# A change to a kernel

A Trainium2 kernel in raw Bass. Each change is traced through the code before it is run; then its result is given, and at the end why.

## The inputs

From the reference program:

~~~python
kernel_name = 'mk_vit_tower_cls_d1_tok_img512_r4_04ffef'
~~~

The reference program's inputs, by name, type and shape:

~~~text
x: float32 [64, 2, 104, 104]
cls_tok: float32 [1, 1, 128]
L0_tok_gamma: float32 [10, 104, 104]
L0_tok_beta: float32 [10, 104, 104]
L0_tok_W: float32 [128, 10, 8, 8]
L0_tok_b: float32 [128]
L0_attn_x_mark_enc: float32 [32, 128, 4]
L0_attn_x_dec: float32 [32, 64, 128]
L0_attn_x_mark_dec: float32 [32, 64, 4]
L0_attn_edge_index: int32 [2, 1024]
L0_attn_W1: float32 [1, 4]
L0_attn_b1: float32 [4]
L0_attn_W2: float32 [4, 4]
L0_attn_b2: float32 [4]
L0_attn_Wp: float32 [128, 640]
L0_attn_bp: float32 [128]
L0_ffn_ln_g: float32 [128]
L0_ffn_ln_b: float32 [128]
L0_ffn_Wq: float32 [128, 128]
L0_ffn_Wk: float32 [128, 128]
L0_ffn_Wv: float32 [128, 128]
L0_ffn_Wo: float32 [128, 128]
L0_ffn_qn_g: float32 [64]
L0_ffn_kn_g: float32 [64]
L0_ffn_gate_W: float32 [128, 8]
L0_ffn_gate_b: float32 [8]
L0_ffn_W1: float32 [8, 128, 512]
L0_ffn_b1: float32 [8, 512]
L0_ffn_W2: float32 [8, 512, 128]
L0_ffn_b2: float32 [8, 128]
~~~

## The kernel

This version passes the check below. Parts that the changes do not touch are left out, as marked.

~~~python
from contextlib import ExitStack
import concourse.bass as bass
from concourse import mybir
F32 = mybir.dt.float32
F16 = mybir.dt.float16
I32 = mybir.dt.int32
ALU = mybir.AluOpType
ACT = mybir.ActivationFunctionType
AX = mybir.AxisListType
B, C, S = 64, 2, 104
HP, PATCH = 4, 8
NP = S // PATCH
FRAME = S + 2 * HP
NG1 = FRAME // PATCH
SHIFTS = 5
D = 128
TOK = NP * NP + 1
NB = 4
G = B // NB
T = NB * TOK
TH = T // 2
QC = TOK // 2
TILES = T // QC
H, DH = 2, 64
E, FF = 8, 512
CH = FF // D
SLOTS = E * CH
GATE_PARTS = ((0, 1), (1, 4), (4, E))
LAG = 3
NHID, NPART = 3, 4
EPS_TOK, EPS_LN, EPS_L2 = 1e-7, 1e-5, 1e-12
EDGES = 1024
EK = EDGES // 128
STAGE = E * FF // 2
AREA = 23800
LN2_SLOTS = {"hx": 3, "hx_lo": 3}
GATE_SLOTS = {"turn": 1, "turned": 0}
QK_SLOTS = {"q": 7, "k": 9, "sums": 15, "root0": 15, "root1": 15, "root2": 17, "kn": 22}
EARLY_SLOTS = {"fix0": 7, "fix1": 7, "fix2": 8, "fix3": 8, "tok_hi": 10, "mean": 13, "dev": 13, "sq": 14,
               "var": 17, "root0": 17, "root1": 19, "root2": 19, "xn": 23, "xn_lo": 24, "edges": 27,
               "relu0": 27, "relu1": 28, "relu2": 29, "relu3": 30}
RSQRT_SEED = 0x5F3759DF
W_ROW = 8
MASKED = -1e30
COUNT = C * SHIFTS * S * S
KP = C * PATCH * PATCH
R1, R0 = 4, 3
COL_B1, COL_TB, COL_BP, COL_LNG, COL_LNB, COL_CLS, COL_QN, COL_KN = 0, 32, 33, 34, 35, 36, 37, 38
PACK_A = {"gamma": SHIFTS * NP * NP, "conv_w": SHIFTS * D}
PACK_B = {"beta": SHIFTS * NP * NP, "cols": 39, "scal": 28, "wp": 5 * D, "wv_t": D, "wo": D,
          "wqk": 2 * D, "gate_w": E, "gate_b": E, "b2": E}
def vit_tower(nc, cells1, cells0, pack_a, pack_b, edge, w1, w2, out):
    with ExitStack() as ctx:
        def sb(name, shape, dt=F32):
            return ctx.enter_context(nc.sbuf_tensor(name, shape, dt))
        def sem(name):
            return ctx.enter_context(nc.semaphore(name))
        bank = [ctx.enter_context(nc.psum_tensor(f"pair{i}", [128, 2, 512], F32)) for i in range(4)]
        hid_ps = bank[0:2]
        eo_ps = bank[2]
        fr_ps = bank[3]
        def flat(pair):
            return pair[:, :, :].rearrange("p b n -> p (b n)")
        def halves(ps):
            return ps[:, :, 0:TH]
        def two(ap):
            return ap.rearrange("p (b n) -> p b n", b=2)
        ht = sb("ht", [128, B * TOK])
# ... lines 69 to 83 left out
        area = sb("area", [128, AREA])
        stage_all = sb("stage_sb", [128, STAGE])
        ident = sb("ident", [128, 128])
# ... lines 87 to 109 left out
        root_in, root, root_t = (sb(n, [QC, 6 * TILES]) for n in ("root_in", "root", "root_t"))
        ROOTS = {"qk": slice(0, 4 * TILES), "ln1": slice(4 * TILES, 5 * TILES), "ln2": slice(5 * TILES, 6 * TILES)}
# ... lines 112 to 115 left out
        rs = sb("rs", [QC, NB * 4])
        lg = sb("lg", [QC, TILES * E])
        lge = sb("lge", [QC, TILES * E])
        gts = sb("gts", [QC, TILES * E])
        gm = sb("gm", [QC, TILES * 2])
        gt_t = sb("gt_t", [E, T])
        root_dram = {kind: nc.dram_tensor(f"root_{kind}", (rows, T), F32, kind="Internal").ap()
                     for kind, rows in (("qk", H), ("ln1", 1), ("ln2", 1))}
        gate_dram = nc.dram_tensor("gate_scratch", (E, T), F32, kind="Internal").ap()
        at = [0]
        def take(n, whole=area):
            at[0] += n
            return whole[:, at[0] - n:at[0]]
        N1, N0 = NG1 * B, NP * B
# ... lines 130 to 141 left out
        dev, sq, h1 = take(T), take(T), take(4 * T)
        sqk, fix = h1[:, 0:T], h1[:, T:T + NB * NP * NP]
        xh, qs, kb, sqq = (take(T) for _ in range(4))
# ... lines 145 to 149 left out
        gbc = take(E * T)
        vp = gbc[0:QC, 0:NB * 512]
        probs = gbc[0:QC, NB * 512:NB * (512 + 6 * QC)]
        assert NB * (512 + 6 * QC) <= (E - 1) * T
        tmp = [take(T) for _ in range(2)]
        pt = [take(6 * QC) for _ in range(2)]
        ln_fac, k_fac = take(T), take(T)
        y32, acc = take(T), take(T)
        yh, yl = take(T // 2).bitcast(F16), take(T // 2).bitcast(F16)
        assert at[0] <= AREA, at[0]
        staged = [stage_all[:, :], area[:, w_at:w_at + STAGE], area[:, w_at + STAGE:w_at + 3 * STAGE]]
        consts_ready, pack_a_in, pack_b_in, edge_in = map(sem, ("consts_ready", "pack_a_in", "pack_b_in", "edge_in"))
        row1_in = [sem(f"row1_in{k}") for k in range(R1)]
# ... lines 163 to 166 left out
        whi_done, wlo_done, oh_step = map(sem, ("whi_done", "wlo_done", "oh_step"))
        w_in = [sem(f"w_in{k}") for k in range(3)]
        pe_prep, act_prep, dve_prep, pool_prep = map(sem, ("pe_prep", "act_prep", "dve_prep", "pool_prep"))
        stat_step, act_stat, pe_stat, mul_done = map(sem, ("stat_step", "act_stat", "pe_stat", "mul_done"))
        conv_done, tok_done = map(sem, ("conv_done", "tok_done"))
        mean_ps, dev_ready, sq_ready, var_ps = map(sem, ("mean_ps", "dev_ready", "sq_ready", "var_ps"))
        var_out, root_ready, root_step, root_out, root_cast = (
            {kind: sem(f"{n}_{kind}") for kind in ROOTS}
            for n in ("var_out", "root_ready", "root_step", "root_out", "root_cast"))
        tokh_ready, tokl_ready, xn_ready, xnh_ready, xnl_ready = map(
            sem, ("tokh_ready", "tokl_ready", "xn_ready", "xnh_ready", "xnl_ready"))
        g_ps, h1_ready, gcn_ps, h2_ready = map(sem, ("g_ps", "h1_ready", "gcn_ps", "h2_ready"))
        mean2_ps, dev2_ready, sq2_ready, var2_ps = map(sem, ("mean2_ps", "dev2_ready", "sq2_ready", "var2_ps"))
        hx_ready, hxh_ready, hxl_ready, split_step = map(sem, ("hx_ready", "hxh_ready", "hxl_ready", "split_step"))
        q_ps, q_ready, k_ps, k_ready = map(sem, ("q_ps", "q_ready", "k_ps", "k_ready"))
        ss_ready, ss_ps, kn_ready = map(sem, ("ss_ready", "ss_ps", "kn_ready"))
        vp_ps, vp_ready, score_ps, max_ready = map(sem, ("vp_ps", "vp_ready", "score_ps", "max_ready"))
        nb_ready, exp_ready, rs_ready, p_ready = map(sem, ("nb_ready", "exp_ready", "rs_ready", "p_ready"))
        pt_ps, pt_ready, pv_ps, y_ready = map(sem, ("pt_ps", "pt_ready", "pv_ps", "y_ready"))
        yh_ready, yl_ready = map(sem, ("yh_ready", "yl_ready"))
        logit_ps, lg_step, lge_ready, gate_step = map(sem, ("logit_ps", "lg_step", "lge_ready", "gate_step"))
        gt_ps, gt_ready, gate_out = map(sem, ("gt_ps", "gt_ready", "gate_out"))
# ... lines 189 to 192 left out
        PREP_PE, PREP_ACT, PREP_DVE = 8, 9, 22
        def col(n):
            return cols[:, n:n + 1]
        def tokens(g):
            return two(ht[:, bass.ds(g * T, T)])
        SCORE = H * 3 * QC
        def score_at(h, c):
            return h * 3 * QC + c * QC, (c + 1) * QC
        def score_ps_at(b):
            return hid_ps[b // 2][0:QC, :, (b % 2) * 3 * QC:(b % 2 + 1) * 3 * QC]
        def hi_on_act(slot):
            return slot % CH > 0
        def his(g, slot):
            return g * (SLOTS - E) + len([n for n in range(slot) if hi_on_act(n)])
        def steps_in(slots, slot):
            return [step for step, n in slots.items() if n == slot]
        def conv_ps(p):
            return (fr_ps, eo_ps)[p % 2]
        def order1(a):
            return 2 * a - 1 if a else 0
        def order0(p):
            return 2 * p + 2
        block = ctx.enter_context(nc.Block())
        @block.sync
        def _(sp):
            def load1(a):
                if a >= R1:
                    sp.wait_ge(mul_done, SHIFTS * (a - R1 + 1))
                    sp.wait_ge(xsum_done, order1(a - R1) + 1)
                    sp.wait_ge(xsq_done, order1(a - R1) + 1)
                sp.dma_start(row1[a % R1], cells1[a]).then_inc(row1_in[a % R1], 16)
            def load0(p):
                if p >= R0:
                    sp.wait_ge(mul_done, SHIFTS * (p - R0 + 1))
                    sp.wait_ge(xsum_done, order0(p - R0) + 1)
                    sp.wait_ge(xsq_done, order0(p - R0) + 1)
                sp.dma_start(row0[p % R0], cells0[p]).then_inc(row0_in[p % R0], 16)
            load0(0)
            load1(1)
            load1(0)
            for p in range(1, NP):
                load1(p + 1)
                load0(p)
                if p == 1:
                    sp.dma_start(packs["pack_b"][:, :], pack_b).then_inc(pack_b_in, 16)
                if p == W_ROW:
                    sp.wait_ge(pe_prep, PREP_PE)
                    sp.wait_ge(dve_prep, PREP_DVE)
                    sp.dma_start(staged[0], w1[:, 0:STAGE]).then_inc(w_in[0], 16)
            sp.wait_ge(stat_step, 9)
            sp.dma_start(staged[1], w1[:, STAGE:2 * STAGE]).then_inc(w_in[1], 16)
            def gates(g, later=True):
                sp.wait_ge(gt_ready, g + 1)
                sp.dma_start(gate_dram, gt_t[:, :]).then_inc(gate_out, 16)
                sp.wait_ge(gate_out, 16 * (g + 1))
                if later:
                    sp.wait_ge(tmp_ready, g * E)
                for n, (e0, e1) in enumerate(GATE_PARTS):
                    sp.dma_start(gbc[:, e0 * T:e1 * T], gate_dram[e0:e1, :].rearrange("e t -> (e t)")
                                 .partition_broadcast(128)).then_inc(gate_in[n], 16)
            def store(g):
                sp.wait_ge(acc_step, E * (g + 1))
                sp.dma_start(out[:, bass.ds(g * T, T)], acc).then_inc(out_done, 16)
            def spread(g, kind, later=True):
                rows, dram = (H if kind == "qk" else 1), root_dram[kind]
                first = {"qk": 2 * TILES, "ln1": 4 * TILES, "ln2": 5 * TILES}[kind]
                sp.wait_ge(root_ready[kind], g + 1)
                for h in range(rows):
                    sp.dma_start(dram[h, :].rearrange("(t p) -> p t", p=QC),
                                 root[:, first + h:first + TILES * rows:rows],
                                 allow_slow_non_contiguous=True).then_inc(root_out[kind], 16)
                sp.wait_ge(root_out[kind], 16 * rows * (g + 1))
                if later:
                    sp.wait_ge({"qk": kn_ready, "ln1": hx_ready, "ln2": xn_ready}[kind], g)
                to, fp = (k_fac, DH) if kind == "qk" else (ln_fac, 128)
                for h in range(rows):
                    sp.dma_start(to[h * fp:(h + 1) * fp, :], dram[h, :].partition_broadcast(fp)
                                 ).then_inc(root_cast[kind], 16)
            spread(0, "ln1", later=False)
            sp.dma_start(staged[2], w2).then_inc(w_in[2], 16)
            spread(0, "ln2", later=False)
            spread(0, "qk", later=False)
            spread(1, "ln1")
            spread(1, "ln2")
            gates(0, later=False)
            with sp.Fori(1, G - 1) as g:
                spread(g, "qk")
                spread(g + 1, "ln1")
                store(g - 1)
                spread(g + 1, "ln2")
                gates(g)
            spread(G - 1, "qk")
            store(G - 2)
            gates(G - 1)
            store(G - 1)
            sp.wait_ge(out_done, 16 * G)
        @block.gpsimd
        def _(pool):
            pool.memset(ident[:, :], 0.0).then_inc(pool_prep, 1)
            pool.memset(mask[:, :], 0.0).then_inc(pool_prep, 1)
            pool.memset(head_m[:, :], 0.0).then_inc(pool_prep, 1)
# ... lines 294 to 300 left out
            for h in range(H):
                pool.memset(head_m[h * DH:(h + 1) * DH, h * DH:(h + 1) * DH], 1.0).then_inc(pool_prep, 1)
            pool.wait_ge(pool_prep, 12)
            pool.affine_select(out=ident[:, :], in_=ident[:, :], compare_op=ALU.not_equal, fill=1.0,
# ... lines 305 to 308 left out
            pool.wait_ge(pool_prep, 15)
            pool.tensor_copy(ident16[:, :], ident[:, :]).then_inc(pool_prep, 1)
            pool.wait_ge(pool_prep, 16)
            pool.tensor_copy(identb[:, :], ident[0:QC, 0:QC]).then_inc(consts_ready, 1)
            n = 0
            for p in range(-1, NP):
# ... lines 315 to 338 left out
            def tokens_lo(g):
                pool.wait_ge(tokh_ready, g + 1)
                pool.tensor_tensor(two(part_l), tokens(g), two(part_h), ALU.subtract).then_inc(tokl_ready, 1)
# ... lines 342 to 351 left out
            def weigh(g, later=True, ahead=True):
                for e in range(E):
                    pool.wait_ge(tmp_ready, g * E + e + 1)
                    if e == 0:
                        if later:
                            pool.wait_ge(out_done, 16 * g)
                        pool.tensor_tensor(two(acc), two(tmp[0]), tokens(g), ALU.add).then_inc(acc_step, 1)
                        if ahead:
                            tokens_lo(g + 2)
                    else:
                        pool.wait_ge(acc_step, g * E + e)
                        pool.tensor_tensor(acc, acc, tmp[e % 2], ALU.add).then_inc(acc_step, 1)
# ... lines 364 to 369 left out
        def _(act):
# ... lines 371 to 395 left out
            def squares1(a):
                act.wait_ge(row1_in[a % R1], 16 * (a // R1 + 1))
                if a >= 2:
                    act.wait_ge(sqsum1_done, a - 1)
                nc.scalar.activation(sq1[a % 2], row1[a % R1], ACT.Square).then_inc(xsq_done, 1)
            def squares0(p):
                act.wait_ge(row0_in[p % R0], 16 * (p // R0 + 1))
                if p >= 2:
                    act.wait_ge(sqsum0_done, p - 1)
                nc.scalar.activation(sq0[p % 2], row0[p % R0], ACT.Square).then_inc(xsq_done, 1)
            def tokens_out(p):
                act.wait_ge(conv_done, p + 1)
                dst = ht[:, :].rearrange("p (b t) -> p t b", t=TOK)[:, 1 + p * NP:1 + (p + 1) * NP, :]
                nc.scalar.activation(dst, flat(conv_ps(p))[:, 0:N0].rearrange("p (j b) -> p j b", b=B),
                                     ACT.Copy).then_inc(tok_done, 1)
# ... lines 411 to 423 left out
            def var_evac(g, kind, ready, n, scale, at):
                act.wait_ge(ready, g + 1)
                nc.scalar.activation(root_in[:, ROOTS[kind]], fr_ps[0:QC, 0, 0:n], ACT.Identity,
                                     bias=eps[0:QC, at:at + 1], scale=scale).then_inc(var_out[kind], 1)
            def early(g, step):
                if step == "tok_hi":
                    act.wait_ge(fixed, NB * (g + 1))
                    nc.scalar.activation(two(part_h), tokens(g), ACT.Copy).then_inc(tokh_ready, 1)
                if step == "sq":
                    act.wait_ge(dev_ready, g + 1)
                    nc.scalar.activation(sq, dev, ACT.Square).then_inc(sq_ready, 1)
                if step == "var":
                    var_evac(g, "ln1", var_ps, TILES, 1.0, 1)
                if step[:4] == "relu":
                    c = int(step[4])
                    act.wait_ge(g_ps, g + 1)
                    nc.scalar.activation(two(h1[:, c * T:(c + 1) * T]), halves(fr_ps), ACT.Relu,
                                         bias=scal[:, 4 + c:5 + c], scale=scal[:, c:c + 1]).then_inc(h1_ready, 1)
            def graph(g, step):
                if step == "sq2":
                    act.wait_ge(dev2_ready, g + 1)
                    nc.scalar.activation(sq, dev, ACT.Square).then_inc(sq2_ready, 1)
                if step == "var2":
                    var_evac(g, "ln2", var2_ps, TILES, 1.0 + EPS_LN, 2)
            def queries_keys(g, step):
                if step == "q":
                    act.wait_ge(q_ps, g + 1)
                    nc.scalar.activation(two(sqq), halves(fr_ps), ACT.Square, bias=att_b[:, 0:1]).then_inc(ss_ready, 1)
                    nc.scalar.activation(two(qs), halves(fr_ps), ACT.Identity, bias=att_b[:, 3:4],
                                         scale=gq[:, 1:2]).then_inc(q_ready, 1)
                if step == "k":
                    act.wait_ge(k_ps, g + 1)
                    nc.scalar.activation(two(sqk), halves(fr_ps), ACT.Square, bias=att_b[:, 1:2]).then_inc(ss_ready, 1)
                    nc.scalar.activation(two(kb), halves(fr_ps), ACT.Identity, bias=att_b[:, 1:2]).then_inc(k_ready, 1)
                if step == "sums":
                    var_evac(g, "qk", ss_ps, 4 * TILES, 1.0, 3)
            def values_evac(g, b, later):
                act.wait_ge(vp_ps, g * NB + b + 1)
                if b == 0 and later:
                    act.wait_ge(tmp_ready, g * E - 1)
                nc.scalar.activation(vp[:, b * 512:(b + 1) * 512], hid_ps[b // 2][0:QC, b % 2, :],
                                     ACT.Copy).then_inc(vp_ready, 1)
            def exps(g, b):
                act.wait_ge(nb_ready, g * (NB // 2) + b // 2 + 1)
                for c in range(2):
                    for h in range(H):
                        n = 4 * b + 2 * c + h
                        o0, w = score_at(h, c)
                        nc.scalar.activation(probs[:, b * SCORE + o0:b * SCORE + o0 + w],
                                             score_ps_at(b)[:, h, c * QC:c * QC + w], ACT.Exp,
                                             bias=nbias[:, n:n + 1], scale=rq[:, n:n + 1],
                                             accum_out=sm[:, n:n + 1]).then_inc(exp_ready, 1)
            def y_evac(g, j):
                act.wait_ge(pv_ps, NB * g + 2 * (j + 1))
                nc.scalar.activation(y32[:, j * TH:(j + 1) * TH], hid_ps[0][:, j, 0:TH], ACT.Identity,
                                     bias=att_b[:, 2:3]).then_inc(y_ready, 1)
            def attention(g, later, ahead):
                for b in range(NB):
                    values_evac(g, b, later)
# ... lines 483 to 492 left out
            def experts(g, slot):
                n = g * SLOTS + slot
                act.wait_ge(hid_ps_ready, n + 1)
                if slot >= NHID:
                    act.wait_ge(hlo_ready, n - NHID + 1)
                nc.scalar.activation(two(hid[slot % NHID]), halves(hid_ps[slot % 2]), ACT.Gelu_apprx_tanh,
                                     bias=col(COL_B1 + slot)).then_inc(hid_ready, 1)
                if hi_on_act(slot):
                    if slot >= NPART:
                        act.wait_ge(chunk_used, n - NPART + 1)
                    nc.scalar.activation(two(hh[slot % NPART]), halves(hid_ps[slot % 2]), ACT.Gelu_apprx_tanh,
                                         bias=col(COL_B1 + slot)).then_inc(hhi_act, 1)
            def ffn(g, ahead):
                for slot in range(SLOTS):
                    experts(g, slot)
                    for step in steps_in(LN2_SLOTS, slot):
                        graph(g + 1, step)
                    for step in steps_in(QK_SLOTS, slot):
                        queries_keys(g + 1, step)
                    if ahead:
                        for step in steps_in(EARLY_SLOTS, slot):
                            early(g + 2, step)
# ... lines 515 to 533 left out
        def _(pe):
# ... lines 535 to 574 left out
            def conv(p):
                if p >= 2:
                    pe.wait_ge(tok_done, p - 1)
                for s in range(SHIFTS):
                    pe.wait_ge(mul_done, SHIFTS * p + s + 1)
                    for a, b in ((0, 512), (512, N0)):
                        last = mm(flat(conv_ps(p))[:, a:b], conv_w[:, s * D:(s + 1) * D], xg[p % 2][s][:, a:b],
                                  start=(s == 0), stop=(s == SHIFTS - 1))
                last.then_inc(conv_done, 1)
            for p in range(NP):
                conv(p)
# ... lines 586 to 589 left out
            def both(lhs, rhs, start=True, stop=True):
                for j in range(2):
                    last = mm(fr_ps[:, j, 0:TH], lhs, rhs[:, j, :], start=start, stop=stop)
                return last
            def of_xn(w_hi, w_lo, stop=True):
                both(w_hi, two(part_h), stop=False)
                both(w_hi, two(part_l), start=False, stop=False)
                return both(w_lo, two(part_h), start=False, stop=stop)
            def means(src):
                for t in range(TILES):
                    last = mm(fr_ps[0:QC, 0, t:t + 1], src[:, t * QC:(t + 1) * QC], mean_m[:, 0:1],
                              start=True, stop=True)
                return last
            def early(g, step, later=True):
                if step == "mean":
                    pe.wait_ge(tokl_ready, g + 1)
                    if later:
                        pe.wait_ge(k_ready, g)
                    both(mean_16[:, :], two(part_h), stop=False)
                    both(mean_16[:, :], two(part_l), start=False).then_inc(mean_ps, 1)
                if step == "var":
                    pe.wait_ge(sq_ready, g + 1)
                    if later:
                        pe.wait_ge(var_out["qk"], g)
                    means(sq).then_inc(var_ps, 1)
                if step == "edges":
                    pe.wait_ge(xnl_ready, g + 1)
                    of_xn(adj_h[:, :], adj_l[:, :]).then_inc(g_ps, 1)
            def graph(g, step):
                if step == "plain":
                    pe.wait_ge(h1_ready, 4 * (g + 1))
                    of_xn(plain_h[:, :], plain_l[:, :], stop=False)
                if step in range(4):
                    last = both(gcn_m[:, step * D:(step + 1) * D], two(h1[:, step * T:(step + 1) * T]),
                                start=False, stop=(step == 3))
                    if step == 3:
                        last.then_inc(gcn_ps, 1)
                if step == "mean2":
                    pe.wait_ge(h2_ready, g + 1)
                    both(mean_m[:, :], tokens(g)).then_inc(mean2_ps, 1)
                if step == "var2":
                    pe.wait_ge(sq2_ready, g + 1)
                    means(sq).then_inc(var2_ps, 1)
            def of_hx(c):
                both(wqk_h[:, c:c + D], two(xh_h), stop=False)
                both(wqk_h[:, c:c + D], two(xh_l), start=False, stop=False)
                return both(wqk_l[:, c:c + D], two(xh_h), start=False)
            def queries_keys(g, step, ahead=True):
                if step == "q":
                    pe.wait_ge(hxl_ready, g + 1)
                    of_hx(0).then_inc(q_ps, 1)
                if step == "k":
                    pe.wait_ge(q_ready, g + 1)
                    of_hx(D).then_inc(k_ps, 1)
                if step == "sums":
                    pe.wait_ge(k_ready, g + 1)
                    pe.wait_ge(ss_ready, 2 * (g + 1))
                    if ahead:
                        pe.wait_ge(dev_ready, g + 2)
                    for n, src in enumerate((sqq, sqk)):
                        for t in range(TILES):
                            c = 2 * (n * TILES + t)
                            last = mm(fr_ps[0:QC, 0, c:c + 2], src[:, t * QC:(t + 1) * QC],
                                      head_m[:, 0:DH + 1:DH], start=True, stop=True)
                    last.then_inc(ss_ps, 1)
            def values(g, b, later):
                if b == 0 and later:
                    pe.wait_ge(hhi_act, his(g, 0) - 1)
                if b == 2 and later:
                    pe.wait_ge(hhi_act, his(g, 0))
                for k in range(2):
                    t = 2 * b + k
                    for n, (x_part, w_part) in enumerate(((xh_h, wvo_h), (xh_l, wvo_h), (xh_h, wvo_l))):
                        last = mm(hid_ps[b // 2][0:QC, b % 2, k * H * D:(k + 1) * H * D],
                                  x_part[:, t * QC:(t + 1) * QC], w_part[:, :], start=(n == 0), stop=(n == 2))
                last.then_inc(vp_ps, 1)
            def scores(g, b):
                if b == 0:
                    pe.wait_ge(kn_ready, g + 1)
                pe.wait_ge(vp_ready, g * NB + 2 * (b // 2) + 2)
                ps = score_ps_at(b)
# ... lines 671 to 678 left out
            def turn_probs(g, b, later):
                pe.wait_ge(p_ready, g * NB + b + 1)
                if b >= 2:
                    pe.wait_ge(pt_ready, g * NB + b - 1)
                elif later:
                    pe.wait_ge(tmp_ready, g * E)
                for n in range(3 * H):
                    last = tr(eo_ps[0:QC, b % 2, n * QC:(n + 1) * QC],
                              probs[:, b * SCORE + n * QC:b * SCORE + (n + 1) * QC], ident[0:QC, 0:QC])
                last.then_inc(pt_ps, 1)
            def weigh(g, b):
                pe.wait_ge(pt_ready, g * NB + b + 1)
                for k in range(2):
                    for h in range(H):
                        v0 = b * 512 + k * H * D + h * D
                        p0 = h * 3 * QC + k * TOK
                        y0 = (b % 2) * TOK
                        last = mm(hid_ps[0][:, b // 2, y0 + k * QC:y0 + TOK], vp[:, v0:v0 + D],
                                  pt[b % 2][0:QC, p0:p0 + TOK - k * QC],
                                  start=(k == 0 and h == 0), stop=(k == 1 and h == H - 1))
                last.then_inc(pv_ps, 1)
            def gates(g, step):
                if step == "turn":
                    pe.wait_ge(gate_step, 3 * (g + 1))
                    for t in range(TILES):
                        b, m = t // NB, t % NB
                        last = tr(eo_ps[0:E, b, m * QC:(m + 1) * QC], gts[:, t * E:(t + 1) * E], ident[0:QC, 0:QC])
                    last.then_inc(gt_ps, 1)
            def attention(g, later, ahead):
                def graph_of(*steps):
                    if ahead:
                        for step in steps:
                            graph(g + 1, step)
# ... lines 712 to 763 left out
            def ffn(g, ahead):
                for slot in range(SLOTS + LAG):
                    if slot < SLOTS:
                        experts_in(g, slot)
                        for step in steps_in(LN2_SLOTS, slot):
                            graph(g + 1, step)
                        for step in steps_in(GATE_SLOTS, slot):
                            gates(g, step)
                        for step in steps_in(QK_SLOTS, slot):
                            queries_keys(g + 1, step, ahead=ahead)
                        if ahead:
                            for step in steps_in(EARLY_SLOTS, slot):
                                early(g + 2, step)
                    else:
                        values(g + 1, slot - SLOTS, True)
                    if slot >= LAG:
                        experts_out(g, slot - LAG)
            pe.wait_ge(split_step, 8)
            for step in EARLY_SLOTS:
                early(0, step, later=False)
            for step in ("plain", 0, 1, 2, 3, "mean2", "var2"):
                graph(0, step)
            for slot in range(SLOTS):
                for step in steps_in(QK_SLOTS, slot):
                    queries_keys(0, step)
                for step in steps_in(EARLY_SLOTS, slot):
                    early(1, step)
# ... lines 791 to 805 left out
        def _(dve):
# ... lines 807 to 849 left out
            def square_sum(a):
                dve.wait_ge(xsq_done, order1(a) + 1)
                if a == 0:
                    v.tensor_scalar(as1, sq1[0], 0.5, None, ALU.mult).then_inc(sqsum1_done, 1)
                else:
                    dve.wait_ge(sqsum1_done, a)
                    v.scalar_tensor_tensor(as1, sq1[a % 2], 0.5 if a == NP else 1.0, as1,
                                           ALU.mult, ALU.add).then_inc(sqsum1_done, 1)
# ... lines 858 to 906 left out
            dve.wait_ge(conv_done, NP)
            def roots(g, kind, n):
                x, y, t = (buf[:, ROOTS[kind]] for buf in (root_in, root, root_t))
                if n == 0:
                    dve.wait_ge(var_out[kind], g + 1)
                    v.tensor_scalar(y.bitcast(I32), x.bitcast(I32), -0.5, float(RSQRT_SEED),
                                    ALU.mult, ALU.add).then_inc(root_step[kind], 1)
                dve.wait_ge(root_step[kind], 9 * g + 3 * n + 1)
                v.scalar_tensor_tensor(t, y, -0.5, y, ALU.mult, ALU.mult).then_inc(root_step[kind], 1)
                dve.wait_ge(root_step[kind], 9 * g + 3 * n + 2)
                v.tensor_tensor(t, t, x, ALU.mult).then_inc(root_step[kind], 1)
                dve.wait_ge(root_step[kind], 9 * g + 3 * n + 3)
                v.scalar_tensor_tensor(y, t, 1.5, y, ALU.add, ALU.mult).then_inc(
                    root_step[kind] if n < 2 else root_ready[kind], 1)
            def early(g, step):
                if step[:3] == "fix":
                    b = int(step[3])
                    fix_b, h_b = fix[:, b * NP * NP:(b + 1) * NP * NP], ht[:, bass.ds(g * T + (b * TOK + 1), NP * NP)]
                    v.scalar_tensor_tensor(fix_b, conv_u[:, :], img[:, bass.ds(g * NB + (B + b), 1)], conv_b[:, :],
                                           ALU.mult, ALU.add).then_inc(fix_step, 1)
                    dve.wait_ge(fix_step, NB * g + (b + 1))
                    v.scalar_tensor_tensor(h_b, h_b, img[:, bass.ds(g * NB + b, 1)], fix_b,
                                           ALU.mult, ALU.add).then_inc(fixed, 1)
                if step == "dev":
                    dve.wait_ge(mean_ps, g + 1)
                    v.tensor_tensor(two(dev), tokens(g), halves(fr_ps), ALU.subtract).then_inc(dev_ready, 1)
                if step[:4] == "root":
                    roots(g, "ln1", int(step[4]))
                if step == "xn":
                    dve.wait_ge(root_cast["ln1"], 16 * (g + 1))
                    v.tensor_tensor(dev, dev, ln_fac, ALU.mult).then_inc(xn_ready, 1)
                    dve.wait_ge(xn_ready, g + 1)
                    v.tensor_copy(part_h, dev).then_inc(xnh_ready, 1)
                if step == "xn_lo":
                    dve.wait_ge(xnh_ready, g + 1)
                    v.tensor_tensor(part_l, dev, part_h, ALU.subtract).then_inc(xnl_ready, 1)
            def graph(g, step):
                if step == "h2":
                    dve.wait_ge(gcn_ps, g + 1)
                    v.scalar_tensor_tensor(tokens(g), halves(fr_ps), gcn_c[:, 0:1], tokens(g),
                                           ALU.add, ALU.add).then_inc(h2_ready, 1)
                if step == "dev2":
                    dve.wait_ge(mean2_ps, g + 1)
                    dve.wait_ge(h2_ready, g + 1)
                    v.tensor_tensor(two(dev), tokens(g), halves(fr_ps), ALU.subtract).then_inc(dev2_ready, 1)
                if step == "roots2":
                    for n in range(3):
                        roots(g, "ln2", n)
                if step == "hx":
                    dve.wait_ge(root_cast["ln2"], 16 * (g + 1))
                    v.scalar_tensor_tensor(xh, dev, col(COL_LNG), ln_fac, ALU.mult, ALU.mult).then_inc(hx_ready, 1)
                    dve.wait_ge(hx_ready, g + 1)
                    v.tensor_copy(xh_h, xh).then_inc(hxh_ready, 1)
                if step == "hx_lo":
                    dve.wait_ge(hxh_ready, g + 1)
                    v.tensor_tensor(xh_l, xh, xh_h, ALU.subtract).then_inc(hxl_ready, 1)
            def queries_keys(g, step):
                if step[:4] == "root":
                    roots(g, "qk", int(step[4]))
                if step == "kn":
                    dve.wait_ge(root_cast["qk"], 16 * H * (g + 1))
                    v.tensor_tensor(kb, kb, k_fac, ALU.mult).then_inc(kn_ready, 1)
            def maxima(g, m):
                dve.wait_ge(score_ps, (g * (NB // 2) + m + 1) * 2)
                mx4 = mx[:, 8 * m:8 * m + 8].rearrange("p (i c h) -> p c i h", c=2, h=H)
                ps = hid_ps[m][0:QC, :, 0:2 * 3 * QC].rearrange("p h (i n) -> p i h n", i=2)
                for c in range(2):
                    v.tensor_reduce(mx4[:, c], ps[:, :, :, c * QC:(2 * c + 1) * QC],
                                    AX.X, ALU.max).then_inc(max_ready, 1)
                dve.wait_ge(max_ready, 2 * (g * (NB // 2) + m + 1))
                v.scalar_tensor_tensor(nbias[:, 8 * m:8 * m + 8], mx[:, 8 * m:8 * m + 8], -1.0,
                                       rq[:, 8 * m:8 * m + 8], ALU.mult, ALU.mult).then_inc(nb_ready, 1)
            def normalise(g, b):
                dve.wait_ge(exp_ready, 4 * (g * NB + b + 1))
                v.reciprocal(rs[:, 4 * b:4 * b + 4], sm[:, 4 * b:4 * b + 4]).then_inc(rs_ready, 1)
                dve.wait_ge(rs_ready, g * NB + b + 1)
                for c in range(2):
                    for h in range(H):
                        o0, w = score_at(h, c)
                        p = probs[:, b * SCORE + o0:b * SCORE + o0 + w]
                        n = 4 * b + 2 * c + h
                        last = v.tensor_scalar(p, p, rs[:, n:n + 1], None, ALU.mult)
                last.then_inc(p_ready, 1)
            def turned(g, b):
                dve.wait_ge(pt_ps, g * NB + b + 1)
                if b >= 2:
                    dve.wait_ge(pv_ps, g * NB + b - 1)
                v.tensor_copy(pt[b % 2][0:QC, :], eo_ps[0:QC, b % 2, 0:SCORE]).then_inc(pt_ready, 1)
            def y_parts(g, j):
                half = slice(j * TH, (j + 1) * TH)
                dve.wait_ge(y_ready, 2 * g + j + 1)
                v.tensor_copy(yh[:, half], y32[:, half]).then_inc(yh_ready, 1)
                dve.wait_ge(yh_ready, 2 * g + j + 1)
                v.tensor_tensor(yl[:, half], y32[:, half], yh[:, half], ALU.subtract).then_inc(yl_ready, 1)
# ... lines 1001 to 1040 left out
            def gates(g, step, later):
                if step == "turned":
                    dve.wait_ge(gt_ps, g + 1)
                    if later:
                        dve.wait_ge(gate_out, 16 * g)
                    v.tensor_copy(two(gt_t[:, :]), halves(eo_ps)[0:E]).then_inc(gt_ready, 1)
            def experts(g, slot):
                n = g * SLOTS + slot
                dve.wait_ge(hid_ready, n + 1)
                if slot >= NPART:
                    dve.wait_ge(chunk_used, n - NPART + 1)
                if hi_on_act(slot):
                    dve.wait_ge(hhi_act, his(g, slot + 1))
                else:
                    v.tensor_copy(hh[slot % NPART], hid[slot % NHID]).then_inc(hhi_dve, 1)
                    dve.wait_ge(hhi_dve, g * E + slot // CH + 1)
                v.tensor_tensor(hl[slot % NPART], hid[slot % NHID], hh[slot % NPART], ALU.subtract).then_inc(hlo_ready, 1)
            def weigh(g, e):
                dve.wait_ge(chunk_used, g * SLOTS + (e + 1) * CH)
                part = [n for n, (e0, e1) in enumerate(GATE_PARTS) if e0 <= e < e1][0]
                dve.wait_ge(gate_in[part], 16 * (g + 1))
                if e >= 2:
                    dve.wait_ge(acc_step, g * E + e - 1)
                v.scalar_tensor_tensor(two(tmp[e % 2]), halves(eo_ps), b2_s[:, e:e + 1],
                                       two(gbc[:, e * T:(e + 1) * T]), ALU.add, ALU.mult).then_inc(tmp_ready, 1)
            def expert_slot(g, slot):
                if slot >= LAG and (slot - LAG) % CH == CH - 1:
                    weigh(g, (slot - LAG) // CH)
                if slot < SLOTS:
                    experts(g, slot)
# ... lines 1071 to 1101 left out
def kernel(**inputs):
# ... lines 1103 to 1105 left out
    def a(name):
        return np.asarray(inputs[name])
    def pack(layout, parts):
        for name, n in layout.items():
            assert parts[name].shape == (128, n), name
        return np.ascontiguousarray(np.concatenate([parts[name] for name in layout], axis=1))
# ... lines 1112 to 1115 left out
    def patches(v):
        return v.reshape(SHIFTS, C, NP, PATCH, NP, PATCH).transpose(1, 3, 5, 0, 2, 4).reshape(KP, -1)
    vectors = [a("L0_ffn_b1").reshape(-1, D), a("L0_tok_b"), a("L0_attn_bp"), a("L0_ffn_ln_g"), a("L0_ffn_ln_b"),
               a("cls_tok").reshape(1, D), np.tile(a("L0_ffn_qn_g"), H), np.tile(a("L0_ffn_kn_g"), H)]
# ... lines 1120 to 1123 left out
    pack_b = pack(PACK_B, {
        "beta": patches(a("L0_tok_beta")),
        "cols": np.concatenate([v.reshape(-1, D) for v in vectors]).T,
        "scal": np.tile(np.concatenate(scalars), (128, 1)),
        "wp": a("L0_attn_Wp").reshape(D, D, 5).transpose(1, 2, 0).reshape(D, -1),
        "wv_t": a("L0_ffn_Wv").T, "wo": a("L0_ffn_Wo"), "wqk": np.concatenate([a("L0_ffn_Wq"), a("L0_ffn_Wk")], axis=1),
        "gate_w": a("L0_ffn_gate_W"), "gate_b": np.tile(a("L0_ffn_gate_b"), (128, 1)),
# ... lines 1131 to 1137 left out
    args = [nc.dram_tensor(n, v.shape, mybir.dt.from_np(v.dtype), kind="ExternalInput").ap() for n, v in arrays.items()]
    args.append(nc.dram_tensor("tower_out", (D, B * TOK), F32, kind="ExternalOutput").ap())
# ... lines 1140 to 1143 left out
~~~

## The check

Each version is built for the chip and then run in the instruction-level simulator with its race detector on. The run must end, and the outputs must be finite and agree with the reference within bounds. A version can fail by a data race, a semaphore race, a deadlock, NaN or inf, wrong values, a read of memory that it has not written, or a refusal by the build. The simulator fills memory that was never written with NaN and refuses most reads of bytes that still belong to an earlier tile.

## Change 1, to the kernel above

~~~diff
--- before.py
+++ after.py
@@ -33,12 +33,12 @@
 EK = EDGES // 128
 STAGE = E * FF // 2
 AREA = 23800
-LN2_SLOTS = {"hx": 3, "hx_lo": 3}
+LN2_SLOTS = {"cast": 0, "hx": 1, "hx_lo": 2}
 GATE_SLOTS = {"turn": 1, "turned": 0}
-QK_SLOTS = {"q": 7, "k": 9, "sums": 15, "root0": 15, "root1": 15, "root2": 17, "kn": 22}
-EARLY_SLOTS = {"fix0": 7, "fix1": 7, "fix2": 8, "fix3": 8, "tok_hi": 10, "mean": 13, "dev": 13, "sq": 14,
-               "var": 17, "root0": 17, "root1": 19, "root2": 19, "xn": 23, "xn_lo": 24, "edges": 27,
-               "relu0": 27, "relu1": 28, "relu2": 29, "relu3": 30}
+QK_SLOTS = {"q": 4, "k": 6, "sums": 9, "root0": 9, "root1": 10, "root2": 10, "wide": 10, "cast": 12, "kn": 12}
+EARLY_SLOTS = {"fix0": 7, "fix1": 7, "fix2": 8, "fix3": 8, "tok_hi": 10, "mean": 14, "dev": 14, "sq": 15,
+               "var": 17, "root0": 17, "root1": 18, "root2": 18, "cast": 20, "xn": 20, "xn_lo": 21, "edges": 24,
+               "relu0": 24, "relu1": 25, "relu2": 26, "relu3": 27}
 RSQRT_SEED = 0x5F3759DF
 W_ROW = 8
 MASKED = -1e30
@@ -119,8 +119,6 @@
         gts = sb("gts", [QC, TILES * E])
         gm = sb("gm", [QC, TILES * 2])
         gt_t = sb("gt_t", [E, T])
-        root_dram = {kind: nc.dram_tensor(f"root_{kind}", (rows, T), F32, kind="Internal").ap()
-                     for kind, rows in (("qk", H), ("ln1", 1), ("ln2", 1))}
         gate_dram = nc.dram_tensor("gate_scratch", (E, T), F32, kind="Internal").ap()
         at = [0]
         def take(n, whole=area):
@@ -153,7 +151,7 @@
         assert NB * (512 + 6 * QC) <= (E - 1) * T
         tmp = [take(T) for _ in range(2)]
         pt = [take(6 * QC) for _ in range(2)]
-        ln_fac, k_fac = take(T), take(T)
+        k_wide = take(TILES * 128)[0:QC, :]
         y32, acc = take(T), take(T)
         yh, yl = take(T // 2).bitcast(F16), take(T // 2).bitcast(F16)
         assert at[0] <= AREA, at[0]
@@ -170,16 +168,16 @@
         stat_step, act_stat, pe_stat, mul_done = map(sem, ("stat_step", "act_stat", "pe_stat", "mul_done"))
         conv_done, tok_done = map(sem, ("conv_done", "tok_done"))
         mean_ps, dev_ready, sq_ready, var_ps = map(sem, ("mean_ps", "dev_ready", "sq_ready", "var_ps"))
-        var_out, root_ready, root_step, root_out, root_cast = (
+        var_out, root_ready, root_step, root_cast = (
             {kind: sem(f"{n}_{kind}") for kind in ROOTS}
-            for n in ("var_out", "root_ready", "root_step", "root_out", "root_cast"))
+            for n in ("var_out", "root_ready", "root_step", "root_cast"))
         tokh_ready, tokl_ready, xn_ready, xnh_ready, xnl_ready = map(
             sem, ("tokh_ready", "tokl_ready", "xn_ready", "xnh_ready", "xnl_ready"))
         g_ps, h1_ready, gcn_ps, h2_ready = map(sem, ("g_ps", "h1_ready", "gcn_ps", "h2_ready"))
         mean2_ps, dev2_ready, sq2_ready, var2_ps = map(sem, ("mean2_ps", "dev2_ready", "sq2_ready", "var2_ps"))
         hx_ready, hxh_ready, hxl_ready, split_step = map(sem, ("hx_ready", "hxh_ready", "hxl_ready", "split_step"))
         q_ps, q_ready, k_ps, k_ready = map(sem, ("q_ps", "q_ready", "k_ps", "k_ready"))
-        ss_ready, ss_ps, kn_ready = map(sem, ("ss_ready", "ss_ps", "kn_ready"))
+        ss_ready, ss_ps, wide_ready, kn_ready = map(sem, ("ss_ready", "ss_ps", "wide_ready", "kn_ready"))
         vp_ps, vp_ready, score_ps, max_ready = map(sem, ("vp_ps", "vp_ready", "score_ps", "max_ready"))
         nb_ready, exp_ready, rs_ready, p_ready = map(sem, ("nb_ready", "exp_ready", "rs_ready", "p_ready"))
         pt_ps, pt_ready, pv_ps, y_ready = map(sem, ("pt_ps", "pt_ready", "pv_ps", "y_ready"))
@@ -253,35 +251,12 @@
             def store(g):
                 sp.wait_ge(acc_step, E * (g + 1))
                 sp.dma_start(out[:, bass.ds(g * T, T)], acc).then_inc(out_done, 16)
-            def spread(g, kind, later=True):
-                rows, dram = (H if kind == "qk" else 1), root_dram[kind]
-                first = {"qk": 2 * TILES, "ln1": 4 * TILES, "ln2": 5 * TILES}[kind]
-                sp.wait_ge(root_ready[kind], g + 1)
-                for h in range(rows):
-                    sp.dma_start(dram[h, :].rearrange("(t p) -> p t", p=QC),
-                                 root[:, first + h:first + TILES * rows:rows],
-                                 allow_slow_non_contiguous=True).then_inc(root_out[kind], 16)
-                sp.wait_ge(root_out[kind], 16 * rows * (g + 1))
-                if later:
-                    sp.wait_ge({"qk": kn_ready, "ln1": hx_ready, "ln2": xn_ready}[kind], g)
-                to, fp = (k_fac, DH) if kind == "qk" else (ln_fac, 128)
-                for h in range(rows):
-                    sp.dma_start(to[h * fp:(h + 1) * fp, :], dram[h, :].partition_broadcast(fp)
-                                 ).then_inc(root_cast[kind], 16)
-            spread(0, "ln1", later=False)
+            sp.wait_ge(conv_done, NP)
             sp.dma_start(staged[2], w2).then_inc(w_in[2], 16)
-            spread(0, "ln2", later=False)
-            spread(0, "qk", later=False)
-            spread(1, "ln1")
-            spread(1, "ln2")
             gates(0, later=False)
             with sp.Fori(1, G - 1) as g:
-                spread(g, "qk")
-                spread(g + 1, "ln1")
                 store(g - 1)
-                spread(g + 1, "ln2")
                 gates(g)
-            spread(G - 1, "qk")
             store(G - 2)
             gates(G - 1)
             store(G - 1)
@@ -457,6 +432,11 @@
                     nc.scalar.activation(two(kb), halves(fr_ps), ACT.Identity, bias=att_b[:, 1:2]).then_inc(k_ready, 1)
                 if step == "sums":
                     var_evac(g, "qk", ss_ps, 4 * TILES, 1.0, 3)
+                if step == "wide":
+                    act.wait_ge(root_ready["qk"], g + 1)
+                    nc.scalar.activation(k_wide.rearrange("p (c d) -> p c d", d=DH),
+                                         root[:, 2 * TILES:4 * TILES].unsqueeze(2).broadcast_to([QC, H * TILES, DH]),
+                                         ACT.Copy).then_inc(wide_ready, 1)
             def values_evac(g, b, later):
                 act.wait_ge(vp_ps, g * NB + b + 1)
                 if b == 0 and later:
@@ -600,18 +580,31 @@
                     last = mm(fr_ps[0:QC, 0, t:t + 1], src[:, t * QC:(t + 1) * QC], mean_m[:, 0:1],
                               start=True, stop=True)
                 return last
+            def cast_roots(g, kind):
+                if kind == "qk":
+                    pe.wait_ge(wide_ready, g + 1)
+                else:
+                    pe.wait_ge(root_ready[kind], g + 1)
+                for t in range(TILES):
+                    if kind == "qk":
+                        rows = k_wide[:, t * 128:(t + 1) * 128]
+                    else:
+                        c = ROOTS[kind].start + t
+                        rows = root[:, c:c + 1].broadcast_to([QC, 128])
+                    last = tr(fr_ps[:, t // NB, (t % NB) * QC:(t % NB + 1) * QC], rows, ident[0:QC, 0:QC])
+                last.then_inc(root_cast[kind], 1)
             def early(g, step, later=True):
                 if step == "mean":
                     pe.wait_ge(tokl_ready, g + 1)
                     if later:
-                        pe.wait_ge(k_ready, g)
+                        pe.wait_ge(kn_ready, g)
                     both(mean_16[:, :], two(part_h), stop=False)
                     both(mean_16[:, :], two(part_l), start=False).then_inc(mean_ps, 1)
                 if step == "var":
                     pe.wait_ge(sq_ready, g + 1)
-                    if later:
-                        pe.wait_ge(var_out["qk"], g)
                     means(sq).then_inc(var_ps, 1)
+                if step == "cast":
+                    cast_roots(g, "ln1")
                 if step == "edges":
                     pe.wait_ge(xnl_ready, g + 1)
                     of_xn(adj_h[:, :], adj_l[:, :]).then_inc(g_ps, 1)
@@ -630,11 +623,13 @@
                 if step == "var2":
                     pe.wait_ge(sq2_ready, g + 1)
                     means(sq).then_inc(var2_ps, 1)
+                if step == "cast":
+                    cast_roots(g, "ln2")
             def of_hx(c):
                 both(wqk_h[:, c:c + D], two(xh_h), stop=False)
                 both(wqk_h[:, c:c + D], two(xh_l), start=False, stop=False)
                 return both(wqk_l[:, c:c + D], two(xh_h), start=False)
-            def queries_keys(g, step, ahead=True):
+            def queries_keys(g, step):
                 if step == "q":
                     pe.wait_ge(hxl_ready, g + 1)
                     of_hx(0).then_inc(q_ps, 1)
@@ -644,14 +639,14 @@
                 if step == "sums":
                     pe.wait_ge(k_ready, g + 1)
                     pe.wait_ge(ss_ready, 2 * (g + 1))
-                    if ahead:
-                        pe.wait_ge(dev_ready, g + 2)
                     for n, src in enumerate((sqq, sqk)):
                         for t in range(TILES):
                             c = 2 * (n * TILES + t)
                             last = mm(fr_ps[0:QC, 0, c:c + 2], src[:, t * QC:(t + 1) * QC],
                                       head_m[:, 0:DH + 1:DH], start=True, stop=True)
                     last.then_inc(ss_ps, 1)
+                if step == "cast":
+                    cast_roots(g, "qk")
             def values(g, b, later):
                 if b == 0 and later:
                     pe.wait_ge(hhi_act, his(g, 0) - 1)
@@ -770,7 +765,7 @@
                         for step in steps_in(GATE_SLOTS, slot):
                             gates(g, step)
                         for step in steps_in(QK_SLOTS, slot):
-                            queries_keys(g + 1, step, ahead=ahead)
+                            queries_keys(g + 1, step)
                         if ahead:
                             for step in steps_in(EARLY_SLOTS, slot):
                                 early(g + 2, step)
@@ -781,7 +776,7 @@
             pe.wait_ge(split_step, 8)
             for step in EARLY_SLOTS:
                 early(0, step, later=False)
-            for step in ("plain", 0, 1, 2, 3, "mean2", "var2"):
+            for step in ("plain", 0, 1, 2, 3, "mean2", "var2", "cast"):
                 graph(0, step)
             for slot in range(SLOTS):
                 for step in steps_in(QK_SLOTS, slot):
@@ -933,8 +928,8 @@
                 if step[:4] == "root":
                     roots(g, "ln1", int(step[4]))
                 if step == "xn":
-                    dve.wait_ge(root_cast["ln1"], 16 * (g + 1))
-                    v.tensor_tensor(dev, dev, ln_fac, ALU.mult).then_inc(xn_ready, 1)
+                    dve.wait_ge(root_cast["ln1"], g + 1)
+                    v.tensor_tensor(two(dev), two(dev), halves(fr_ps), ALU.mult).then_inc(xn_ready, 1)
                     dve.wait_ge(xn_ready, g + 1)
                     v.tensor_copy(part_h, dev).then_inc(xnh_ready, 1)
                 if step == "xn_lo":
@@ -953,8 +948,9 @@
                     for n in range(3):
                         roots(g, "ln2", n)
                 if step == "hx":
-                    dve.wait_ge(root_cast["ln2"], 16 * (g + 1))
-                    v.scalar_tensor_tensor(xh, dev, col(COL_LNG), ln_fac, ALU.mult, ALU.mult).then_inc(hx_ready, 1)
+                    dve.wait_ge(root_cast["ln2"], g + 1)
+                    v.scalar_tensor_tensor(two(xh), two(dev), col(COL_LNG), halves(fr_ps),
+                                           ALU.mult, ALU.mult).then_inc(hx_ready, 1)
                     dve.wait_ge(hx_ready, g + 1)
                     v.tensor_copy(xh_h, xh).then_inc(hxh_ready, 1)
                 if step == "hx_lo":
@@ -964,8 +960,8 @@
                 if step[:4] == "root":
                     roots(g, "qk", int(step[4]))
                 if step == "kn":
-                    dve.wait_ge(root_cast["qk"], 16 * H * (g + 1))
-                    v.tensor_tensor(kb, kb, k_fac, ALU.mult).then_inc(kn_ready, 1)
+                    dve.wait_ge(root_cast["qk"], g + 1)
+                    v.tensor_tensor(two(kb), two(kb), halves(fr_ps), ALU.mult).then_inc(kn_ready, 1)
             def maxima(g, m):
                 dve.wait_ge(score_ps, (g * (NB // 2) + m + 1) * 2)
                 mx4 = mx[:, 8 * m:8 * m + 8].rearrange("p (i c h) -> p c i h", c=2, h=H)
~~~

### Trace

1. Hunks in order.
   - The slot tables change: ln2 gets `cast` 0, `hx` 1, `hx_lo` 2. QK moves earlier, with `wide` 10 and `cast` 12. EARLY moves, with `cast` 20.
   - `root_dram` goes. `ln_fac, k_fac` become `k_wide` [QC, 1024].
   - Semaphore `root_out` goes, `wide_ready` comes, and `root_cast` now counts 1 per group.
   - SP loses every `spread`. The w2 load waits `conv_done >= NP`.
   - ACT gains `wide`, which reads `root` and writes `k_wide`.
   - PE gains `cast_roots`, eight `tr` into `fr_ps`. `mean` waits `kn_ready`. The waits on `var_out["qk"]` and `dev_ready` g+2 go.
   - The PE prologue graph list gains `cast`.
   - DVE `xn`, `hx`, `kn` read `halves(fr_ps)`.

2. Sizes. TOK=170, T=680, TH=340, QC=85, TILES=8. `ln_fac, k_fac` took 1360 columns and `k_wide` takes 8*128=1024, so `area` shrinks by 336. The later `y32, acc, yh, yl` shift down together. `take` keeps them disjoint.

3. Do the transposes fill what DVE reads? t=0 writes `fr_ps[:, 0, 0:85]`, t=3 writes 255:340, t=4 writes bank half 1 at 0:85, and t=7 ends at 340. Input [85,128] gives output [128,85]. `halves` reads [128,2,340], all written. `two(dev)` puts token column t*85 at the same place. Each half stays within one 2 KiB bank (340 fp32 = 1360 bytes).

4. Is the right root broadcast? For ln1, `ROOTS["ln1"].start`=32, giving columns 32..39, one per tile. For ln2 they are 40..47. For qk, sums writes column 2*(n*8+t)+h, so k sits at 16+2t+h. `wide` takes `root[:, 16:32]`, and c=2t+h fills `k_wide` 64c..64c+63. Tile t reads 128t..128t+127, so head h lands on partitions 64h..64h+63. That is what `to[h * fp:(h + 1) * fp, :]` did.

5. Operand legality. DVE `xn`, `hx` and `kn` each have one PSUM input; the `[128,1]` column in `hx` is SBUF. ACT reads a step-0 source in SBUF. PE reads a step-0 stationary operand, fp32, partitions from dim 0. The Trainium skill states that later dims are plain element steps, and step 0 is such a step. The definition of `tr` is in left-out lines; it already serves fp32 inputs with `ident[0:QC, 0:QC]`.

6. Who owns `fr_ps` through one middle ffn(g)?
   - PE `cast` ln2(g+1) waits `root_ready["ln2"] >= g+2`. Those roots waited `var_out`, so ACT has read the variances.
   - DVE `hx` reads and then `hx_lo` increments `hxl_ready`. PE `q` waits `hxl_ready >= g+2`.
   - ACT reads twice and increments `q_ready`; PE `k` waits it. ACT queue order puts the square before the Identity, and `sums` also waits `ss_ready`.
   - `sums` waits `k_ready`. ACT `var_evac`, DVE roots, ACT `wide` (waits `root_ready["qk"]`), then PE `cast` waits `wide_ready`.
   - DVE `kn` reads. PE `mean`(g+2) waits `kn_ready >= g+2`, which is kn of group g+1. This closes the new read.

7. And the second half? `dev` increments `dev_ready`, ACT `sq` follows, and PE `var` waits `sq_ready`. The dropped `var_out["qk"]` wait is implied: `kn` follows `cast`, `wide`, the roots and `var_out`. `cast` waits `root_ready["ln1"]`, `xn` reads, and `edges` waits `xnl_ready`, which follows `xnh_ready` and `xn_ready`. `plain` waits four `h1_ready` per group.

8. The removed `dev_ready` g+2 wait in `sums` protected a mean issued before sums (slot 13 before 15). Now sums is slot 9 and mean slot 14, so keeping it would have been a cycle. Its removal fits the order.

9. Prologue. PE runs early(0) with mean, var, cast, edges (no kn wait, `later=False`), then graph(0) ending in `cast`. Then in slots: q 4, k 6, sums 9, cast 12, early(1) mean 14 waiting `kn_ready >= 1`. The first `kn` supplies that. The ACT and DVE prologues are partly left out, so whether `wide` is reached there is not visible; PE walks the dictionaries.

10. Can the slot order deadlock?
   - PE 12 waits ACT `wide` 10, which waits DVE `root2` 10. DVE slot 10 runs `weigh` e=1, needing chunk 8, that is experts_out(7) in PE slot 10. Fine.
   - PE 14 waits DVE `kn` 12. DVE experts(12) needs chunk_used from experts_out(8), PE slot 11.
   - PE `var` 17 needs ACT `sq` 15, which needs DVE `dev` 14. There `weigh` e=2 needs experts_out(11), issued in PE slot 14 after mean. Fine.
   - PE 20 needs DVE `root2` 18, with `weigh` e=3 needing experts_out(15), PE slot 18.
   - PE 24 needs DVE `xn_lo` 21.
   - Pool: `tokens_lo(g+2)` waits ACT slot 10, and mean at 14 waits Pool. Its `acc_step` is needed again by DVE only from slot 18, since e=2 needs one step already given.
   - DVE `turned` (0) waits PE `turn` (1). PE `cast` at 0 needs only DVE's earlier ln2 roots, whose place is in attention, partly left out.

11. Overwrites of reused buffers. `k_wide`: ACT `wide`(g+1) comes after `ss_ps`(g+1), issued on PE after `cast`(g). `root`, for ln1 and ln2: the n=0 write waits `var_out`, downstream of PE work after the cast that read it. `root_in`: the next `var_evac` follows the PE cast that waited for `root_ready`. `root_step` still adds 4+3+2=9 per group.

12. Earlier ACT `k` at slot 6 writes `sqk` = h1[0:T]. The gcn reads of h1 finished before `h2`, hence before `hx`. Fixes at 7 and 8 use h1[T:T+676], disjoint. `relu0` rewrites h1 only after `g_ps`, later on PE than sums. `q` and `k` overwrite `qs` and `kb` after PE has passed the scores of g.

13. SP. Does anything depend on the removed traffic? `store(g-1)` waits `acc_step`, `gates(g)` waits `gt_ready` and `tmp_ready`; neither used a spread. Rewriting `gate_dram` follows DVE `weigh` of the previous group, which waited on every `gate_in`.

14. The w2 load now starts at `conv_done >= 13` after `stat_step >= 9`, instead of after ln1 roots of group 0. Convolution reads are done, and with them the muls; `stat_step` covers the image statistics, as far as the printed lines suggest. Could `staged[2]` overlap `fix` or `sq` of early(0), now concurrent? `w_at` is in left-out lines. `dev` could not have overlapped, being live across the old load too. This stays open as a risk without a printed line against it.

15. Weighing. No fault follows from the printed lines. The riskiest new access is DVE's `kn` read of `fr_ps` against the next group's mean, closed by `pe.wait_ge(kn_ready, g)`. The remaining doubt is the w2 load's place and the hidden prologues. The forecast is a pass.

Verdict before the run: it passes the check (chance of passing: 82 in 100).

### Result

The version passed the check. It also gave the right result on a Trainium2 chip.

## Why change 1 passed

A near version failed with a data race:

~~~text
RaceCondition: Single-core race (core 0)
WRITE(area) without proper synchronization with prior op READ(area) which is PE instruction #153, but this WRITE is only synchronized with PE instructions through #142. The current op is SDMA packets on HWDGE queue of SP (qSPDynamicHW) engines 0,1,2,3,4,5,6,7,8,9,10,11,12,13,14,15 (#30 on engine 0).
Prior Instruction I-1609 :  PE Matmult wait:S[mul_done]>=61 out=[dt.float32@pair3_set:[[1024, 128], [1, 512]]] in=[dt.float32@area_set+12992:[[23800, 128], [1, 512]], dt.float32@pack_a_sb_set+845:[[1485, 128], [1, 128]]] start_tensor_calc=True stop_tensor_calc=False tile_size=(128, 128) tile_position=(0, 0) 
[cut]
~~~

From that version to this one:

~~~diff
--- before.py
+++ after.py
@@ -252,4 +252,5 @@
                 sp.wait_ge(acc_step, E * (g + 1))
                 sp.dma_start(out[:, bass.ds(g * T, T)], acc).then_inc(out_done, 16)
+            sp.wait_ge(conv_done, NP)
             sp.dma_start(staged[2], w2).then_inc(w_in[2], 16)
             gates(0, later=False)
~~~

The weakest place is the w2 load into `staged[2]`, which is a slice of `area`. The convolution reads `xg` from `area` too. In the earlier kernel `spread(0, "ln1", later=False)` stood before that load. Its `sp.wait_ge(root_ready[kind], g + 1)` needed a DVE result computed after `dve.wait_ge(conv_done, NP)`. The change deletes every `spread`, and that ordering goes with them.

The line that replaces it is `sp.wait_ge(conv_done, NP)`. `conv` increments `conv_done` once per patch row on its last matmul, so 13 means that all convolution reads are finished. The Trainium skill states that matmuls complete in program order.

The near version differs only by lacking this line. Its message names an SP-queue DMA write to `area`, ordered with PE only through #142, against PE read #153. That matmul waits `mul_done` >= 61 = 5*12 + 0 + 1, so it is row p=12, shift 0, and `pack_a` offset 845 = 5*169 is the first `conv_w` column. The rule comes from the message and the code: a DMA may overwrite bytes of `area` only after a wait that covers the last PE read of those bytes. `stat_step` 9 did not cover it. The near version on a chip: not run.

The new broadcasts through `fr_ps` are held by `pe.wait_ge(kn_ready, g)` and the ready-semaphore chains.

The trace in hindsight. The forecast was right. Step 14 decided it: it saw that the w2 load had followed the ln1 roots and that `conv_done >= 13` now covers the convolution reads. Step 2 is wrong in its wording: the columns taken from `area` fall by 336, but `area` itself does not shrink, since `AREA` stays 23800, which is also the row length in the message. Step 15 ranked the `kn` read of `fr_ps` as riskiest, while the near run broke at the w2 load, which step 15 kept only as a remaining doubt. Step 13 looked for dependence on the removed spreads only in `store` and `gates`. Step 14's doubt about `staged[2]` against `fix` or `sq` rested on the left-out `w_at`. The simulator pass found no such race, and the chip run gave the right result. The left-out prologues of step 9 and the attention order of step 10 did not deadlock.

To carry over. When a block of DMA transfers and waits is removed from a queue, check what its waits also ordered for the next DMA on that queue, above all a load into memory that other engines read in an earlier phase.
